# A change to a kernel

A Trainium2 kernel in Tile for eight cores. Each change is traced through the code before it is run; then its result is given, and at the end why.

## The inputs

From the reference program:

~~~python
kernel_name = 'mk_macaron_d1_jaxref_r8_1d2403'
_drawn_inputs = setup_float32
def setup_float32(seed: int=0):
    np.random.seed(seed)
    _w = jnp.asarray
    def _L0_attn_setup():
        import jax, jax.numpy as jnp
        import numpy as np
        FP32_EPS = 1.1920929e-07
        def rms_norm(x):
            return x * jax.lax.rsqrt(jnp.mean(x * x, axis=-1, keepdims=True) + FP32_EPS)
        key = jax.random.key(0)
        k1, k2, k3, k4 = jax.random.split(key, 4)
        n_embd, n_qkv = (128, 128)
        B, T = (4, 1024)
        def casted_init(k, out_f, in_f):
            s = 3.0 ** 0.5 * in_f ** (-0.5)
            return jax.random.uniform(k, (out_f, in_f), jnp.float32, -s, s)
        return {'x': jax.random.normal(k1, (B, T, n_embd), jnp.float32), 'w_qkv': casted_init(k2, 3 * n_qkv, n_embd), 'w_swiglu': casted_init(k3, 2 * n_embd, n_qkv), 'w_out': casted_init(k4, n_embd, n_embd)}
    _L0_attn_in = _L0_attn_setup()
    def _L0_ffn_setup():
        import jax, jax.numpy as jnp
        import numpy as np
        B, S, D, F, E, NS, K = (2, 128, 128, 512, 8, 8, 2)
        FS = F // NS
        key = jax.random.key(0)
        ks = jax.random.split(key, 8)
        scale = 0.02
        return {'hidden_states': jax.random.normal(ks[0], (B, S, D), jnp.float32), 'gate_W': jax.random.normal(ks[1], (E, D), jnp.float32) * scale, 'w1_e': jax.random.normal(ks[2], (E, D, F), jnp.float32) * scale, 'w3_e': jax.random.normal(ks[3], (E, D, F), jnp.float32) * scale, 'w2_e': jax.random.normal(ks[4], (E, F, D), jnp.float32) * scale, 'w1_s': jax.random.normal(ks[5], (NS, D, FS), jnp.float32) * scale, 'w3_s': jax.random.normal(ks[6], (NS, D, FS), jnp.float32) * scale, 'w2_s': jax.random.normal(ks[7], (NS, FS, D), jnp.float32) * scale}
    _L0_ffn_in = _L0_ffn_setup()
    _d = {'L0_attn_x': _L0_attn_in['x'], 'L0_attn_w_qkv': _L0_attn_in['w_qkv'], 'L0_attn_w_swiglu': _L0_attn_in['w_swiglu'], 'L0_attn_w_out': _L0_attn_in['w_out'], 'L0_ffn_gate_W': _L0_ffn_in['gate_W'], 'L0_ffn_w1_e': _L0_ffn_in['w1_e'], 'L0_ffn_w3_e': _L0_ffn_in['w3_e'], 'L0_ffn_w2_e': _L0_ffn_in['w2_e'], 'L0_ffn_w1_s': _L0_ffn_in['w1_s'], 'L0_ffn_w3_s': _L0_ffn_in['w3_s'], 'L0_ffn_w2_s': _L0_ffn_in['w2_s']}
    _x0 = _d['L0_attn_x']
    _d['L0_attn_x'] = jax.random.normal(jax.random.fold_in(jax.random.key(0), 1), (16, 256, 128), dtype=_x0.dtype)
    del _x0
    return _d
def setup_float32(seed=0):
    import zlib
    import numpy as np
    out = dict(_drawn_inputs(seed))
    spreads = {}
    factors = {'L0_attn_w_qkv': 5.879,
     'L0_attn_w_swiglu': 5.195,
     'L0_attn_w_out': 5.105,
     'L0_ffn_gate_W': 8.0,
     'L0_ffn_w1_e': 8.0,
     'L0_ffn_w3_e': 8.0,
     'L0_ffn_w2_e': 8.0,
     'L0_ffn_w1_s': 8.0,
     'L0_ffn_w3_s': 8.0,
     'L0_ffn_w2_s': 8.0}
    for name, (base, spread) in spreads.items():
        noise = np.random.default_rng([zlib.crc32(name.encode()), seed]).standard_normal(out[name].shape)
        drawn = base * np.exp(spread * noise) if base else spread * noise
        out[name] = jnp.asarray(drawn.astype(out[name].dtype))
    for name, factor in factors.items():
        out[name] = (out[name] * factor).astype(out[name].dtype)
    return out
def setup_inputs():
    return {k: jnp.asarray(v).astype(jnp.bfloat16) for k, v in setup_float32(0).items()}
~~~

## The kernel

This version passes the check below.

~~~python
import math
from concourse import mybir
F32 = mybir.dt.float32
BF16 = mybir.dt.bfloat16
ACT = mybir.ActivationFunctionType
ALU = mybir.AluOpType
EPS = 1e-5
EPS2 = 1.1920929e-07
NCH = 4
NB = {"h": 2, "u": 2, "acc": 1, "m": 3}
OFF = (3, 6)
PE, AC, DV, PL = "PE", "Activation", "DVE", "Pool"
SEND = {PE: 0.21, AC: 0.17, DV: 0.18, PL: 0.10, "DMA": 0.0}
class Op:
    __slots__ = ("eng", "dur", "fn", "deps", "prio", "alloc", "frees", "end", "pending", "ready", "users", "at")
class Sched:
    def __init__(self):
        self.ops = []
    def add(self, eng, dur, fn, deps=(), prio=0.0, alloc=None, frees=(), at=0.0):
        op = Op()
        op.eng, op.dur, op.fn, op.prio = eng, dur, fn, (prio, len(self.ops))
        op.deps = [d for d in deps if d is not None]
        op.alloc, op.frees, op.end, op.users, op.at = alloc, list(frees), None, [], at
        op.ready = at
        op.pending = len(op.deps)
        for d in op.deps:
            d.users.append(op)
        self.ops.append(op)
        return op
    def run(self):
        free = {k: [0.0] * n for k, n in NB.items()}
        clock = {PE: 0.0, AC: 0.0, DV: 0.0, PL: 0.0}
        pool = {e: [o for o in self.ops if o.eng == e and o.pending == 0] for e in clock}
        order = []
        left = len(self.ops)
        while left:
            best = None
            for e, ops in pool.items():
                t = clock[e]
                for o in ops:
                    s = max(t, o.ready)
                    if o.alloc:
                        if not free[o.alloc]:
                            continue
                        s = max(s, min(free[o.alloc]))
                    key = (s, o.prio)
                    if best is None or key < best[0]:
                        best = (key, o, s)
            assert best is not None, "no operation can start"
            _, o, s = best
            pool[o.eng].remove(o)
            o.end = s + o.dur
            clock[o.eng] = o.end
            if o.alloc:
                free[o.alloc].remove(min(free[o.alloc]))
            for k in o.frees:
                free[k].append(o.end + SEND[o.eng])
            for u in o.users:
                lag = SEND[o.eng] if (o.eng != PE or u.eng != PE) else 0.0
                if o.eng == u.eng and o.eng in (AC, DV):
                    lag = 0.13
                if u.eng == PL and o.eng != PL:
                    lag += 0.05
                u.ready = max(u.ready, o.end + lag)
                u.pending -= 1
                if u.pending == 0:
                    pool[u.eng].append(u)
            order.append((s, len(order), o))
            left -= 1
        for _, _, o in order:
            o.fn()
        return max(clock.values())
def input_shard_spec():
    return {"L0_attn_x": (("core_a", "core_b", "hbm"), None, None)}
def kernel(tc, ins, outs):
    nc = tc.nc
    x_in = ins["L0_attn_x"]
    out = outs[0]
    with (
        tc.sbuf_pool(name="const", bufs=1) as cp,
        tc.sbuf_pool(name="work", bufs=8) as wp,
        tc.sbuf_pool(name="hot", bufs=20) as hp,
        tc.psum_pool(name="psh", bufs=NB["h"]) as ph,
        tc.psum_pool(name="psu", bufs=NB["u"]) as pu,
        tc.psum_pool(name="psa", bufs=NB["acc"]) as pa,
        tc.psum_pool(name="psm", bufs=NB["m"]) as pm,
    ):
        xb = cp.tile([128, NCH, 128], BF16, name="xb")
        xv = x_in.rearrange("s (j p) d -> p (s j) d", p=128)
        nc.sync.dma_start(out=xb[:, 0:1], in_=xv[:, 0:1])
        gw_r = cp.tile([8, 128], BF16, name="gw_r")
        nc.sync.dma_start(out=gw_r[:], in_=ins["L0_ffn_gate_W"][:, :])
        w1s = cp.tile([128, 8, 64], BF16, name="w1s")
        w3s = cp.tile([128, 8, 64], BF16, name="w3s")
        w2s = cp.tile([128, 4, 128], BF16, name="w2s")
        nc.sync.dma_start(out=w1s[:], in_=ins["L0_ffn_w1_s"].rearrange("n d f -> d n f"))
        nc.sync.dma_start(out=w3s[:], in_=ins["L0_ffn_w3_s"].rearrange("n d f -> d n f"))
        nc.sync.dma_start(out=xb[:, 1:4], in_=xv[:, 1:4])
        nc.sync.dma_start(out=w2s[:], in_=ins["L0_ffn_w2_s"].rearrange("n f d -> (n f) d").rearrange("(p c) d -> p c d", c=4))
        w1g, w3g, w2g = {}, {}, {}
        wdram = (ins["L0_ffn_w1_e"], ins["L0_ffn_w3_e"], ins["L0_ffn_w2_e"])
        watt_r = cp.tile([128, 6, 128], BF16, name="watt_r")
        for e in range(8):
            t1 = cp.tile([128, 512], BF16, name=f"w1_{e}")
            t3 = cp.tile([128, 512], BF16, name=f"w3_{e}")
            t2 = cp.tile([128, 4, 128], BF16, name=f"w2_{e}")
            nc.sync.dma_start(out=t1[:], in_=wdram[0][e])
            nc.sync.dma_start(out=t3[:], in_=wdram[1][e])
            nc.sync.dma_start(out=t2[:], in_=wdram[2][e].rearrange("(p c) d -> p c d", c=4))
            w1g[e], w3g[e], w2g[e] = t1, t3, t2
        nc.sync.dma_start(out=watt_r[:, 0:3], in_=ins["L0_attn_w_qkv"].rearrange("(c p) d -> p c d", p=128))
        nc.sync.dma_start(out=watt_r[:, 3:5], in_=ins["L0_attn_w_swiglu"].rearrange("(c p) d -> p c d", p=128))
        nc.sync.dma_start(out=watt_r[:, 5], in_=ins["L0_attn_w_out"][:, :])
        ident = cp.tile([128, 128], BF16, name="ident")
        triu = cp.tile([128, 128], BF16, name="triu")
        ones = cp.tile([128, 128], BF16, name="ones")
        nc.vector.memset(ones[:], 1.0)
        nc.gpsimd.affine_select(out=ident[:], in_=ones[:], pattern=[[-1, 128]], compare_op=ALU.is_equal, fill=0.0, base=0, channel_multiplier=1)
        negh = cp.tile([128, 2], F32, name="negh")
        nc.vector.memset(negh[:], -0.5)
        neg1 = cp.tile([128, 8], F32, name="neg1")
        nc.vector.memset(neg1[:], -1.0)
        qkeps = cp.tile([128, 2], F32, name="qkeps")
        nc.vector.memset(qkeps[:, 0:1], 4.0 * EPS2)
        nc.vector.memset(qkeps[:, 1:2], 16.0 * EPS2)
        nc.gpsimd.affine_select(out=triu[:], in_=ones[:], pattern=[[1, 128]], compare_op=ALU.is_ge, fill=0.0, base=0, channel_multiplier=-1)
        gw_ps = pm.tile([128, 8], BF16, name="m")
        nc.tensor.transpose(gw_ps[:], gw_r[:], ident[:8, :8])
        gwT = cp.tile([128, 8], BF16, name="gwT")
        nc.vector.tensor_copy(gwT[:], gw_ps[:])
        nc.vector.tensor_scalar(out=w2s[:], in0=w2s[:], scalar1=0.03125, scalar2=None, op0=ALU.mult)
        S = Sched()
        T = {}
        def tl(pool, shape, dt, name):
            return pool.tile(shape, dt, name=name)
        def vop(eng, dur, key, pool, shape, dt, emit, deps, prio, tag=None, **kw):
            def fn():
                if key is not None:
                    T[key] = pool.tile(shape, dt, name=tag or key)
                emit()
            return S.add(eng, dur, fn, deps, prio, **kw)
        def stats(k, x, extra, prio, deps):
            n = 2 if extra else 1
            def f1():
                T[k + "st"] = wp.tile([128, 6], F32, name="st")
                nc.vector.bn_stats(T[k + "st"][:], x())
            o1 = S.add(DV, 0.202, f1, deps, prio)
            def f2():
                T[k + "mv"] = wp.tile([128, 2], F32, name="mv")
                nc.vector.bn_aggr(T[k + "mv"][:], T[k + "st"][:])
            o2 = S.add(DV, 0.075, f2, [o1], prio)
            def f3():
                mv = T[k + "mv"]
                ve = T[k + "ve"] = wp.tile([128, 2], F32, name="ve")
                nc.vector.tensor_scalar(out=ve[:, 0:1], in0=mv[:, 1:2], scalar1=EPS, scalar2=None, op0=ALU.add)
                if extra:
                    nc.vector.tensor_scalar(out=ve[:, 1:2], in0=mv[:, 1:2], scalar1=1.0 + EPS2, scalar2=EPS2 * EPS, op0=ALU.mult, op1=ALU.add)
            o3 = S.add(DV, 0.07 * n, f3, [o2], prio)
            def f4():
                rs = T[k + "rs"] = wp.tile([128, 2], F32, name="rs")
                nc.gpsimd.tensor_tensor(out=rs[:, 0:n], in0=T[k + "ve"][:, 0:n], in1=negh[:, 0:n], op=ALU.pow)
            return S.add(PL, 0.345 + 0.16 * n, f4, [o3], prio)
        def transposed(k, src, prio, deps):
            def f1():
                T[k + "ps"] = pm.tile([128, 128], BF16, name="m")
                nc.tensor.transpose(T[k + "ps"][:], src(), ident[:])
            o1 = S.add(PE, 0.066, f1, deps, prio, alloc="m")
            def f2():
                T[k] = cp.tile([128, 128], BF16, name=k)
                nc.scalar.copy(out=T[k][:], in_=T[k + "ps"][:])
            return S.add(AC, 0.158, f2, [o1], prio, frees=["m"])
        def prep(k, x, prio, deps):
            o = stats(k, x, False, prio, deps)
            def f():
                T[k + "xn"] = wp.tile([128, 128], BF16, name="xn")
                nc.vector.tensor_scalar(out=T[k + "xn"][:], in0=x(), scalar1=T[k + "mv"][:, 0:1], scalar2=T[k + "rs"][:, 0:1], op0=ALU.subtract, op1=ALU.mult)
            oxn = S.add(DV, 0.256, f, [o], prio)
            oT = transposed(k + "xnT", lambda: T[k + "xn"][:], prio, [oxn])
            def f():
                T[k + "lg"] = pm.tile([128, 8], F32, name="m")
                nc.tensor.matmul(T[k + "lg"][:], lhsT=T[k + "xnT"][:], rhs=gwT[:], start=True, stop=True)
            o = S.add(PE, 0.03, f, [oT], prio, alloc="m")
            def f():
                lg = T[k + "lg"]
                mx = T[k + "mx"] = wp.tile([128, 8], F32, name="mx")
                nc.vector.max(out=mx[:], in_=lg[:])
                z = T[k + "z"] = wp.tile([128, 8], F32, name="z")
                nc.vector.tensor_scalar(out=z[:], in0=lg[:], scalar1=mx[:, 0:1], scalar2=-0.5, op0=ALU.subtract, op1=ALU.mult)
                mk = T[k + "mk"] = wp.tile([128, 8], F32, name="mk")
                nc.vector.tensor_scalar(out=mk[:], in0=lg[:], scalar1=mx[:, 1:2], scalar2=0.25, op0=ALU.is_ge, op1=ALU.mult)
            o = S.add(DV, 0.5, f, [o], prio, frees=["m"])
            def f():
                t = T[k + "t"] = wp.tile([128, 8], F32, name="t")
                nc.scalar.activation(out=t[:], in_=T[k + "z"][:], func=ACT.Tanh)
            o = S.add(AC, 0.1, f, [o], prio)
            def f():
                a = wp.tile([128, 8], F32, name="a")
                nc.vector.tensor_scalar(out=a[:], in0=T[k + "t"][:], scalar1=1.0, scalar2=None, op0=ALU.add)
                r = wp.tile([128, 8], F32, name="r")
                nc.vector.reciprocal(r[:], a[:])
                ex = wp.tile([128, 8], F32, name="ex")
                sm = wp.tile([128, 1], F32, name="sm")
                nc.vector.scalar_tensor_tensor(out=ex[:], in0=r[:], scalar=2.0, in1=neg1[:], op0=ALU.mult, op1=ALU.add, accum_out=sm[:])
                rsm = wp.tile([128, 1], F32, name="rsm")
                nc.vector.reciprocal(rsm[:], sm[:])
                gt = T[k + "gt"] = wp.tile([128, 8], BF16, name="gt")
                nc.vector.scalar_tensor_tensor(out=gt[:], in0=ex[:], scalar=rsm[:, 0:1], in1=T[k + "mk"][:], op0=ALU.mult, op1=ALU.mult)
            o = S.add(DV, 1.0, f, [o], prio)
            xo_ = []
            for eg in range(2):
                def f(eg=eg):
                    if eg == 0:
                        T[k + "xg"] = cp.tile([128, 8, 128], BF16, name=k + "xg")
                    dg = T[k + f"dg{eg}"] = wp.tile([128, 4, 128], BF16, name="dg")
                    nc.gpsimd.tensor_tensor(
                        out=dg[:],
                        in0=ident[:].unsqueeze(1).broadcast_to([128, 4, 128]),
                        in1=T[k + "gt"][:, eg * 4:eg * 4 + 4].unsqueeze(2).broadcast_to([128, 4, 128]),
                        op=ALU.mult)
                o1 = S.add(PL, 0.995, f, [o], prio)
                def f(eg=eg):
                    ps = T[k + f"xgp{eg}"] = pm.tile([128, 4, 128], F32, name="m")
                    nc.tensor.matmul(ps[:], lhsT=T[k + "xn"][:], rhs=T[k + f"dg{eg}"][:], start=True, stop=True)
                o2 = S.add(PE, 0.263, f, [o1], prio, alloc="m")
                def f(eg=eg):
                    nc.scalar.copy(out=T[k + "xg"][:, eg * 4:eg * 4 + 4], in_=T[k + f"xgp{eg}"][:])
                xo_.append(S.add(AC, 0.478, f, [o2], prio, frees=["m"]))
            return oT, xo_
        w1sf = w1s[:].rearrange("p n f -> p (n f)")
        w3sf = w3s[:].rearrange("p n f -> p (n f)")
        st = {"step": 0, "prevS": None}
        def ffn(k, oT, oxg, wat):
            ostart = None
            for b in range(9):
                e = b - 1
                p = 1000.0 + st["step"]
                st["step"] += 1
                if e < 0:
                    w1, w3, w2 = w1sf, w3sf, w2s
                else:
                    w1, w3, w2 = w1g[e][:], w3g[e][:], w2g[e]
                w1 = w1.rearrange("p (q c) -> p c q", c=4)
                w3 = w3.rearrange("p (q c) -> p c q", c=4)
                kk = f"{k}_{b}"
                at = wat[b]
                def f(kk=kk, w1=w1):
                    h = T[kk + "h"] = ph.tile([128, 4, 128], F32, name="h")
                    for c in range(4):
                        nc.tensor.matmul(h[:, c], lhsT=w1[:, c], rhs=T[k + "xnT"][:], start=True, stop=True)
                oh = S.add(PE, 0.263, f, [oT], p, alloc="h", at=at)
                def f(kk=kk, w3=w3, e=e):
                    u = T[kk + "u"] = pu.tile([128, 4, 128], F32, name="u")
                    mv3 = T[k + "xnT"][:] if e < 0 else T[k + "xg"][:, e]
                    for c in range(4):
                        nc.tensor.matmul(u[:, c], lhsT=w3[:, c], rhs=mv3, start=True, stop=True)
                ou = S.add(PE, 0.263, f, [oT, oh, None if e < 0 else oxg[e // 4]], p, alloc="u", at=at + 0.4)
                def f(kk=kk):
                    sg = T[kk + "sg"] = hp.tile([128, 4, 128], BF16, name="sg")
                    nc.scalar.activation(out=sg[:], in_=T[kk + "h"][:], func=ACT.Silu)
                osg = S.add(AC, 0.478, f, [oh], p, frees=["h"])
                if b in OFF:
                    def f(kk=kk):
                        uc = T[kk + "uc"] = hp.tile([128, 4, 128], BF16, name="uc")
                        nc.scalar.copy(out=uc[:], in_=T[kk + "u"][:])
                    ouc = S.add(AC, 0.478, f, [ou], p, frees=["u"])
                    def f(kk=kk):
                        g = T[kk + "g"] = hp.tile([128, 4, 128], BF16, name="g")
                        nc.gpsimd.tensor_tensor(out=g[:], in0=T[kk + "sg"][:], in1=T[kk + "uc"][:], op=ALU.mult)
                    og = S.add(PL, 0.98, f, [osg, ouc], p)
                else:
                    def f(kk=kk):
                        g = T[kk + "g"] = hp.tile([128, 4, 128], BF16, name="g")
                        nc.vector.tensor_tensor(out=g[:], in0=T[kk + "sg"][:], in1=T[kk + "u"][:], op=ALU.mult)
                    og = S.add(DV, 0.602, f, [osg, ou], p, frees=["u"])
                def f(kk=kk, w2=w2, b=b):
                    if b == 0:
                        T[k + "acc"] = pa.tile([128, 128], F32, name="acc")
                    for c in range(4):
                        nc.tensor.matmul(T[k + "acc"][:], lhsT=T[kk + "g"][:, c], rhs=w2[:, c], start=b == 0 and c == 0, stop=b == 8 and c == 3)
                st["prevS"] = S.add(PE, 0.263, f, [og, st["prevS"]], p, alloc="acc" if b == 0 else None, at=at + 0.8)
            return st["prevS"]
        watt = cp.tile([128, 6, 128], BF16, name="watt")
        def load_watt(at):
            def f():
                wps = T["wps"] = pm.tile([128, 6, 128], BF16, name="m")
                for i in range(6):
                    nc.tensor.transpose(wps[:, i], watt_r[:, i], ident[:])
            o = S.add(PE, 0.4, f, [], 50.0, alloc="m", at=at)
            def f():
                nc.scalar.copy(out=watt[:], in_=T["wps"][:])
            return S.add(AC, 0.7, f, [o], 50.0, frees=["m"])
        wqkvT = watt[:, 0:3].rearrange("p a b -> p (a b)")
        owkv = {}
        def attn(k, ch, prio, ox1, ow):
            x1 = lambda: T[k + "x1"][:]
            o = stats(k + "A", x1, True, prio, [ox1])
            def f():
                hr = T[k + "hr"] = wp.tile([128, 128], BF16, name="hr")
                nc.vector.tensor_scalar(out=hr[:], in0=x1(), scalar1=T[k + "Amv"][:, 0:1], scalar2=T[k + "Ars"][:, 1:2], op0=ALU.subtract, op1=ALU.mult)
            ohr = S.add(DV, 0.256, f, [o], prio)
            def f():
                rs, mv = T[k + "Ars"], T[k + "Amv"]
                r1 = wp.tile([128, 1], F32, name="r1")
                nc.gpsimd.tensor_scalar(out=r1[:], in0=rs[:, 0:1], scalar1=1.0, scalar2=None, op0=ALU.add)
                mr = wp.tile([128, 1], F32, name="mr")
                nc.gpsimd.tensor_tensor(out=mr[:], in0=mv[:, 0:1], in1=rs[:, 0:1], op=ALU.mult)
                xl = T[k + "xl"] = wp.tile([128, 128], F32, name="xl")
                nc.gpsimd.tensor_scalar(out=xl[:], in0=x1(), scalar1=r1[:, 0:1], scalar2=mr[:, 0:1], op0=ALU.mult, op1=ALU.subtract)
            oxl = S.add(PL, 1.2, f, [o], prio + 0.9)
            ohT = transposed(k + "hrT", lambda: T[k + "hr"][:], prio, [ohr])
            def f():
                q = T[k + "qkv"] = pm.tile([128, 3, 128], F32, name="m")
                nc.tensor.matmul(q[:], lhsT=T[k + "hrT"][:], rhs=wqkvT, start=True, stop=True)
            oq = S.add(PE, 0.2, f, [ohT, ow], prio, alloc="m")
            def f():
                ss = T[k + "ss"] = wp.tile([128, 2], F32, name="ss")
                junk = wp.tile([128, 128], BF16, name="junk")
                for i in range(2):
                    nc.scalar.activation(out=junk[:], in_=T[k + "qkv"][:, i], func=ACT.Square, scale=(2.0, 4.0)[i] / math.sqrt(128.0), accum_out=ss[:, i:i + 1])
            o = S.add(AC, 0.5, f, [oq], prio)
            def f():
                v = T[k + "v"] = wp.tile([128, 128], BF16, name="v")
                nc.scalar.copy(out=v[:], in_=T[k + "qkv"][:, 2])
            ov_ = S.add(AC, 0.158, f, [oq], prio + 0.5)
            def f():
                se = T[k + "se"] = wp.tile([128, 2], F32, name="se")
                nc.vector.tensor_tensor(out=se[:], in0=T[k + "ss"][:], in1=qkeps[:], op=ALU.add)
            o = S.add(DV, 0.073, f, [o], prio)
            def f():
                rr = T[k + "rr"] = wp.tile([128, 2], F32, name="rr")
                nc.gpsimd.tensor_tensor(out=rr[:], in0=T[k + "se"][:], in1=negh[:], op=ALU.pow)
            o = S.add(PL, 0.665, f, [o], prio)
            def f():
                tk = T[k + "tk"] = wp.tile([128, 128], F32, name="tk")
                nc.scalar.activation(out=tk[:], in_=T[k + "qkv"][:, 1], func=ACT.Tanh, scale=T[k + "rr"][:, 1:2])
            otk = S.add(AC, 0.251, f, [o], prio)
            def f():
                tq = T[k + "tq"] = wp.tile([128, 128], F32, name="tq")
                nc.scalar.activation(out=tq[:], in_=T[k + "qkv"][:, 0], func=ACT.Tanh, scale=T[k + "rr"][:, 0:1])
            otq = S.add(AC, 0.251, f, [o, ov_], prio, frees=["m"])
            def f():
                a = T[k + "ea"] = wp.tile([128, 128], F32, name="ea")
                nc.vector.tensor_scalar(out=a[:], in0=T[k + "tk"][:], scalar1=-1.0, scalar2=1.0, op0=ALU.mult, op1=ALU.add)
            o = S.add(DV, 0.135, f, [otk], prio)
            def f():
                r = T[k + "er"] = wp.tile([128, 128], F32, name="er")
                nc.vector.reciprocal(r[:], T[k + "ea"][:])
            o = S.add(DV, 0.869, f, [o], prio)
            def f():
                s = T[k + "es"] = wp.tile([128, 128], F32, name="es")
                nc.vector.scalar_tensor_tensor(out=s[:], in0=T[k + "tk"][:], scalar=1.0, in1=T[k + "er"][:], op0=ALU.add, op1=ALU.mult)
            o = S.add(DV, 0.202, f, [o], prio)
            def f():
                wkv = T[f"wkv{ch}"] = cp.tile([128, 2, 128], BF16, name=f"wkv{ch}")
                s = T[k + "es"]
                nc.vector.tensor_tensor(out=wkv[:, 0], in0=s[:], in1=s[:], op=ALU.mult)
            o = S.add(DV, 0.202, f, [o], prio)
            def f():
                wkv = T[f"wkv{ch}"]
                nc.vector.tensor_tensor(out=wkv[:, 1], in0=wkv[:, 0], in1=T[k + "v"][:], op=ALU.mult)
            o = S.add(DV, 0.14, f, [o, ov_], prio)
            owkv[ch] = o
            def f():
                c_ps = T[k + "c"] = pm.tile([128, 2, 128], F32, name="m")
                if ch % 2:
                    nc.tensor.matmul(c_ps[:], lhsT=ones[:], rhs=T[f"wkv{ch - 1}"][:], start=True, stop=False)
                nc.tensor.matmul(c_ps[:], lhsT=triu[:], rhs=T[f"wkv{ch}"][:], start=ch % 2 == 0, stop=True)
            oc = S.add(PE, 0.262 if ch % 2 else 0.131, f, [o, owkv[ch - 1] if ch % 2 else None], prio, alloc="m")
            def f():
                d = T[k + "d"] = wp.tile([128, 128], F32, name="d")
                nc.vector.tensor_scalar(out=d[:], in0=T[k + "c"][:, 0], scalar1=1e-6, scalar2=None, op0=ALU.add)
            o = S.add(DV, 0.198, f, [oc], prio)
            def f():
                rd = T[k + "rd"] = wp.tile([128, 128], F32, name="rd")
                nc.vector.reciprocal(rd[:], T[k + "d"][:])
            o = S.add(DV, 0.869, f, [o], prio)
            def f():
                zz = T[k + "zz"] = wp.tile([128, 128], F32, name="zz")
                nc.vector.scalar_tensor_tensor(out=zz[:], in0=T[k + "tq"][:], scalar=1.0, in1=T[k + "rd"][:], op0=ALU.add, op1=ALU.mult)
            o = S.add(DV, 0.202, f, [o, otq], prio)
            def f():
                y = T[k + "y"] = wp.tile([128, 128], BF16, name="y")
                nc.vector.scalar_tensor_tensor(out=y[:], in0=T[k + "zz"][:], scalar=0.5, in1=T[k + "c"][:, 1], op0=ALU.mult, op1=ALU.mult)
            o = S.add(DV, 0.202, f, [o], prio, frees=["m"])
            o = transposed(k + "yT", lambda: T[k + "y"][:], prio, [o])
            def f():
                uv = T[k + "uv"] = pm.tile([128, 2, 128], F32, name="m")
                for i in (1, 0):
                    nc.tensor.matmul(uv[:, i], lhsT=watt[:, 3 + i], rhs=T[k + "yT"][:], start=True, stop=True)
            ouv = S.add(PE, 0.131, f, [o], prio, alloc="m")
            def f():
                sg = T[k + "sgA"] = wp.tile([128, 128], BF16, name="sgA")
                nc.scalar.activation(out=sg[:], in_=T[k + "uv"][:, 1], func=ACT.Silu)
            o = S.add(AC, 0.158, f, [ouv], prio)
            def f():
                p = T[k + "pA"] = wp.tile([128, 128], BF16, name="pA")
                nc.vector.tensor_tensor(out=p[:], in0=T[k + "sgA"][:], in1=T[k + "uv"][:, 0], op=ALU.mult)
            o = S.add(DV, 0.202, f, [o], prio, frees=["m"])
            def f():
                ps = T[k + "o"] = pm.tile([128, 128], F32, name="m")
                nc.tensor.matmul(ps[:], lhsT=T[k + "pA"][:], rhs=watt[:, 5], start=True, stop=True)
            o = S.add(PE, 0.066, f, [o], prio, alloc="m")
            def f():
                x2 = T[k + "x2"] = cp.tile([128, 128], F32, name=k + "x2")
                nc.vector.tensor_tensor(out=x2[:], in0=T[k + "xl"][:], in1=T[k + "o"][:], op=ALU.add)
            return S.add(DV, 0.202, f, [o, oxl], prio, frees=["m"])
        LOAD0 = 2.9
        wat1 = [LOAD0 + 1.3] + [LOAD0 + 1.6 + 1.13 * (e + 1) for e in range(8)]
        wat0 = [0.0] * 9
        pr, o2 = {}, {}
        for ch in range(NCH):
            pr[ch] = prep(f"a{ch}", lambda ch=ch: xb[:, ch], float(ch) if ch == 0 else 100.0 + ch, [S.add(DV, 0.01, lambda: None, [], 0.0, at=2.0 if ch == 0 else 4.0)])
        ow = load_watt(LOAD0 + 11.5)
        for ch in range(NCH):
            oS = ffn(f"a{ch}", *pr[ch], wat1)
            k = f"c{ch}"
            def f(ch=ch, k=k):
                x1 = T[k + "x1"] = wp.tile([128, 128], F32, name="x1")
                nc.vector.tensor_tensor(out=x1[:], in0=xb[:, ch], in1=T[f"a{ch}acc"][:], op=ALU.add)
            ox1 = S.add(DV, 0.202, f, [oS], 10.0, frees=["acc"])
            ox2 = attn(k, ch, 20.0 + ch, ox1, ow)
            o2[ch] = (ox2, prep(f"b{ch}", lambda k=k: T[k + "x2"][:], 20.0 + ch, [ox2]))
        xo = cp.tile([128, NCH, 128], BF16, name="xo")
        every = [cp.tile([128, 8, 128], BF16, name=f"ev{s}") for s in range(NCH)]
        incs = []
        ov = out.rearrange("(r s) (j p) d -> s j p r d", s=2, j=2)
        for ch in range(NCH):
            oS = ffn(f"b{ch}", *o2[ch][1], wat0)
            def f(ch=ch):
                nc.vector.tensor_tensor(out=xo[:, ch], in0=T[f"c{ch}x2"][:], in1=T[f"b{ch}acc"][:], op=ALU.add)
            oxo = S.add(DV, 0.202, f, [oS], 10.0, frees=["acc"])
            def f(ch=ch):
                cc = T["cc"]
                cc.remote_dma_broadcast_einops(every[ch][:], xo[:, ch], remote_sem=cc.sems[ch], repeat="R p f -> S p R f")
                cc.wait_inc(cc.sems[ch], 16, acquire=[every[ch][:]])
                nc.sync.dma_start(out=ov[ch // 2, ch % 2], in_=every[ch][:])
            S.add(PL, 0.1, f, [oxo], 10.0)
        with tc.collective(replica_groups=[list(range(8))], shared_outs=[e[:] for e in every], sems=NCH) as cc:
            T["cc"] = cc
            with tc.manual_schedule(engines={mybir.EngineType.PE, mybir.EngineType.Activation, mybir.EngineType.DVE, mybir.EngineType.Pool}):
                print("estimated", S.run())
~~~

## The check

Each version is built for the chip and then run in the instruction-level simulator with its race detector on. The run must end, and the outputs must be finite and agree with the reference within bounds. A version can fail by a data race, a semaphore race, a deadlock, NaN or inf, wrong values, a read of memory that it has not written, or a refusal by the build. The simulator fills memory that was never written with NaN and refuses most reads of bytes that still belong to an earlier tile. Tile gives a tile its slot at its first write; tiles of one tag take their slots in the order in which the code first writes them, while other ready work may be reordered; a deadlock over slots is found when the kernel is built.

## Change 1, to the kernel above

~~~diff
--- before.py
+++ after.py
@@ -7,21 +7,22 @@
 EPS = 1e-5
 EPS2 = 1.1920929e-07
 NCH = 4
-NB = {"h": 2, "u": 2, "acc": 1, "m": 3}
+NB = {"h": 2, "u": 2, "acc": 2, "m": 2}
 OFF = (3, 6)
-PE, AC, DV, PL = "PE", "Activation", "DVE", "Pool"
-SEND = {PE: 0.21, AC: 0.17, DV: 0.18, PL: 0.10, "DMA": 0.0}
+PE, AC, DV, PL, SP = "PE", "Activation", "DVE", "Pool", "SP"
+WINDOW = 0.06
+SEND = {PE: 0.21, AC: 0.17, DV: 0.18, PL: 0.10, SP: 0.0}
 class Op:
-    __slots__ = ("eng", "dur", "fn", "deps", "prio", "alloc", "frees", "end", "pending", "ready", "users", "at")
+    __slots__ = ("eng", "dur", "fn", "deps", "prio", "alloc", "group", "frees", "end", "pending", "ready", "users", "at", "lag", "name")
 class Sched:
     def __init__(self):
         self.ops = []
-    def add(self, eng, dur, fn, deps=(), prio=0.0, alloc=None, frees=(), at=0.0):
+    def add(self, eng, dur, fn, deps=(), prio=0.0, alloc=None, frees=(), at=0.0, lag=0.0, group=None, name=None):
         op = Op()
         op.eng, op.dur, op.fn, op.prio = eng, dur, fn, (prio, len(self.ops))
         op.deps = [d for d in deps if d is not None]
         op.alloc, op.frees, op.end, op.users, op.at = alloc, list(frees), None, [], at
-        op.ready = at
+        op.ready, op.lag, op.group, op.name = at, lag, group, name
         op.pending = len(op.deps)
         for d in op.deps:
             d.users.append(op)
@@ -29,30 +30,39 @@
         return op
     def run(self):
         free = {k: [0.0] * n for k, n in NB.items()}
-        clock = {PE: 0.0, AC: 0.0, DV: 0.0, PL: 0.0}
+        clock = {PE: 0.0, AC: 0.0, DV: 0.0, PL: 0.0, SP: 0.0}
         pool = {e: [o for o in self.ops if o.eng == e and o.pending == 0] for e in clock}
+        groups = set()
         order = []
         left = len(self.ops)
         while left:
             best = None
             for e, ops in pool.items():
                 t = clock[e]
+                cand = []
                 for o in ops:
                     s = max(t, o.ready)
-                    if o.alloc:
+                    if o.alloc and o.group not in groups:
                         if not free[o.alloc]:
                             continue
                         s = max(s, min(free[o.alloc]))
-                    key = (s, o.prio)
-                    if best is None or key < best[0]:
-                        best = (key, o, s)
+                    cand.append((s, o.prio, o))
+                if not cand:
+                    continue
+                lim = min(c[0] for c in cand) + WINDOW
+                s, p, o = min((c for c in cand if c[0] <= lim), key=lambda c: (c[1], c[0]))
+                key = (s, p)
+                if best is None or key < best[0]:
+                    best = (key, o, s)
             assert best is not None, "no operation can start"
             _, o, s = best
             pool[o.eng].remove(o)
             o.end = s + o.dur
             clock[o.eng] = o.end
-            if o.alloc:
+            if o.alloc and o.group not in groups:
                 free[o.alloc].remove(min(free[o.alloc]))
+                if o.group is not None:
+                    groups.add(o.group)
             for k in o.frees:
                 free[k].append(o.end + SEND[o.eng])
             for u in o.users:
@@ -61,7 +71,7 @@
                     lag = 0.13
                 if u.eng == PL and o.eng != PL:
                     lag += 0.05
-                u.ready = max(u.ready, o.end + lag)
+                u.ready = max(u.ready, o.end + lag + o.lag)
                 u.pending -= 1
                 if u.pending == 0:
                     pool[u.eng].append(u)
@@ -127,7 +137,14 @@
         gw_ps = pm.tile([128, 8], BF16, name="m")
         nc.tensor.transpose(gw_ps[:], gw_r[:], ident[:8, :8])
         gwT = cp.tile([128, 8], BF16, name="gwT")
-        nc.vector.tensor_copy(gwT[:], gw_ps[:])
+        nc.vector.tensor_scalar(out=gwT[:], in0=gw_ps[:], scalar1=0.5, scalar2=None, op0=ALU.mult)
+        e_hi = cp.tile([2, 128], BF16, name="e_hi")
+        e_df = cp.tile([2, 1], F32, name="e_df")
+        epsr = cp.tile([2, 128], BF16, name="epsr")
+        nc.vector.memset(e_hi[:], 1e-6)
+        nc.vector.tensor_scalar(out=e_df[:], in0=e_hi[:, 0:1], scalar1=-1.0, scalar2=1e-6, op0=ALU.mult, op1=ALU.add)
+        nc.vector.tensor_scalar(out=epsr[:], in0=ones[0:2, :], scalar1=e_df[:, 0:1], scalar2=None, op0=ALU.mult)
+        nc.vector.memset(epsr[0:1, :], 1e-6)
         nc.vector.tensor_scalar(out=w2s[:], in0=w2s[:], scalar1=0.03125, scalar2=None, op0=ALU.mult)
         S = Sched()
         T = {}
@@ -184,53 +201,64 @@
                 lg = T[k + "lg"]
                 mx = T[k + "mx"] = wp.tile([128, 8], F32, name="mx")
                 nc.vector.max(out=mx[:], in_=lg[:])
-                z = T[k + "z"] = wp.tile([128, 8], F32, name="z")
-                nc.vector.tensor_scalar(out=z[:], in0=lg[:], scalar1=mx[:, 0:1], scalar2=-0.5, op0=ALU.subtract, op1=ALU.mult)
+            omx = S.add(DV, 0.08, f, [o], prio)
+            def f():
+                t = T[k + "t"] = wp.tile([128, 8], F32, name="t")
+                nc.scalar.activation(out=t[:], in_=T[k + "lg"][:], func=ACT.Tanh, scale=-1.0, bias=T[k + "mx"][:, 0:1])
+            o = S.add(AC, 0.12, f, [omx], prio)
+            def f():
                 mk = T[k + "mk"] = wp.tile([128, 8], F32, name="mk")
-                nc.vector.tensor_scalar(out=mk[:], in0=lg[:], scalar1=mx[:, 1:2], scalar2=0.25, op0=ALU.is_ge, op1=ALU.mult)
-            o = S.add(DV, 0.5, f, [o], prio, frees=["m"])
-            def f():
-                t = T[k + "t"] = wp.tile([128, 8], F32, name="t")
-                nc.scalar.activation(out=t[:], in_=T[k + "z"][:], func=ACT.Tanh)
-            o = S.add(AC, 0.1, f, [o], prio)
-            def f():
-                a = wp.tile([128, 8], F32, name="a")
+                nc.vector.tensor_scalar(out=mk[:], in0=T[k + "lg"][:], scalar1=T[k + "mx"][:, 1:2], scalar2=0.25, op0=ALU.is_ge, op1=ALU.mult)
+            omk = S.add(DV, 0.09, f, [omx, o], prio, frees=["m"])
+            def f():
+                a = T[k + "a"] = wp.tile([128, 8], F32, name="a")
                 nc.vector.tensor_scalar(out=a[:], in0=T[k + "t"][:], scalar1=1.0, scalar2=None, op0=ALU.add)
-                r = wp.tile([128, 8], F32, name="r")
-                nc.vector.reciprocal(r[:], a[:])
-                ex = wp.tile([128, 8], F32, name="ex")
-                sm = wp.tile([128, 1], F32, name="sm")
-                nc.vector.scalar_tensor_tensor(out=ex[:], in0=r[:], scalar=2.0, in1=neg1[:], op0=ALU.mult, op1=ALU.add, accum_out=sm[:])
-                rsm = wp.tile([128, 1], F32, name="rsm")
-                nc.vector.reciprocal(rsm[:], sm[:])
+            o = S.add(DV, 0.07, f, [o], prio)
+            def f():
+                r = T[k + "r"] = wp.tile([128, 8], F32, name="r")
+                nc.vector.reciprocal(r[:], T[k + "a"][:])
+            o = S.add(DV, 0.119, f, [o], prio)
+            def f():
+                ex = T[k + "ex"] = wp.tile([128, 8], F32, name="ex")
+                sm = T[k + "sm"] = wp.tile([128, 1], F32, name="sm")
+                nc.vector.scalar_tensor_tensor(out=ex[:], in0=T[k + "r"][:], scalar=2.0, in1=neg1[:], op0=ALU.mult, op1=ALU.add, accum_out=sm[:])
+            o = S.add(DV, 0.15, f, [o], prio)
+            def f():
+                rsm = T[k + "rsm"] = wp.tile([128, 1], F32, name="rsm")
+                nc.vector.reciprocal(rsm[:], T[k + "sm"][:])
+            o = S.add(DV, 0.075, f, [o], prio)
+            def f():
                 gt = T[k + "gt"] = wp.tile([128, 8], BF16, name="gt")
-                nc.vector.scalar_tensor_tensor(out=gt[:], in0=ex[:], scalar=rsm[:, 0:1], in1=T[k + "mk"][:], op0=ALU.mult, op1=ALU.mult)
-            o = S.add(DV, 1.0, f, [o], prio)
+                nc.vector.scalar_tensor_tensor(out=gt[:], in0=T[k + "ex"][:], scalar=T[k + "rsm"][:, 0:1], in1=T[k + "mk"][:], op0=ALU.mult, op1=ALU.mult)
+            o = S.add(DV, 0.085, f, [o, omk], prio)
+            def f():
+                T[k + "gp"] = pm.tile([8, 128], BF16, name="m")
+                nc.tensor.transpose(T[k + "gp"][:], T[k + "gt"][:], ident[:])
+            o = S.add(PE, 0.066, f, [o], prio, alloc="m")
+            def f():
+                T[k + "gT"] = wp.tile([8, 128], BF16, name="gT")
+                nc.scalar.copy(out=T[k + "gT"][:], in_=T[k + "gp"][:])
+            o = S.add(AC, 0.158, f, [o], prio, frees=["m"])
+            def f():
+                T[k + "gb"] = cp.tile([128, 8, 128], BF16, name=k + "gb")
+                nc.sync.dma_start(out=T[k + "gb"][:].rearrange("p e t -> e p t"), in_=T[k + "gT"][:].unsqueeze(1).broadcast_to([8, 128, 128]))
+            o = S.add(SP, 0.4, f, [o], prio, lag=3.2)
             xo_ = []
             for eg in range(2):
                 def f(eg=eg):
                     if eg == 0:
                         T[k + "xg"] = cp.tile([128, 8, 128], BF16, name=k + "xg")
-                    dg = T[k + f"dg{eg}"] = wp.tile([128, 4, 128], BF16, name="dg")
+                    sl = slice(eg * 4, eg * 4 + 4)
                     nc.gpsimd.tensor_tensor(
-                        out=dg[:],
-                        in0=ident[:].unsqueeze(1).broadcast_to([128, 4, 128]),
-                        in1=T[k + "gt"][:, eg * 4:eg * 4 + 4].unsqueeze(2).broadcast_to([128, 4, 128]),
-                        op=ALU.mult)
-                o1 = S.add(PL, 0.995, f, [o], prio)
-                def f(eg=eg):
-                    ps = T[k + f"xgp{eg}"] = pm.tile([128, 4, 128], F32, name="m")
-                    nc.tensor.matmul(ps[:], lhsT=T[k + "xn"][:], rhs=T[k + f"dg{eg}"][:], start=True, stop=True)
-                o2 = S.add(PE, 0.263, f, [o1], prio, alloc="m")
-                def f(eg=eg):
-                    nc.scalar.copy(out=T[k + "xg"][:, eg * 4:eg * 4 + 4], in_=T[k + f"xgp{eg}"][:])
-                xo_.append(S.add(AC, 0.478, f, [o2], prio, frees=["m"]))
+                        out=T[k + "xg"][:, sl], in0=T[k + "gb"][:, sl],
+                        in1=T[k + "xnT"][:].unsqueeze(1).broadcast_to([128, 4, 128]), op=ALU.mult)
+                xo_.append(S.add(PL, 0.995, f, [o, oT], prio))
             return oT, xo_
         w1sf = w1s[:].rearrange("p n f -> p (n f)")
         w3sf = w3s[:].rearrange("p n f -> p (n f)")
         st = {"step": 0, "prevS": None}
         def ffn(k, oT, oxg, wat):
-            ostart = None
+            oS = []
             for b in range(9):
                 e = b - 1
                 p = 1000.0 + st["step"]
@@ -272,13 +300,15 @@
                         g = T[kk + "g"] = hp.tile([128, 4, 128], BF16, name="g")
                         nc.vector.tensor_tensor(out=g[:], in0=T[kk + "sg"][:], in1=T[kk + "u"][:], op=ALU.mult)
                     og = S.add(DV, 0.602, f, [osg, ou], p, frees=["u"])
-                def f(kk=kk, w2=w2, b=b):
-                    if b == 0:
+                def f(kk=kk, w2=w2):
+                    n = T.setdefault(k + "n", 0)
+                    if n == 0:
                         T[k + "acc"] = pa.tile([128, 128], F32, name="acc")
                     for c in range(4):
-                        nc.tensor.matmul(T[k + "acc"][:], lhsT=T[kk + "g"][:, c], rhs=w2[:, c], start=b == 0 and c == 0, stop=b == 8 and c == 3)
-                st["prevS"] = S.add(PE, 0.263, f, [og, st["prevS"]], p, alloc="acc" if b == 0 else None, at=at + 0.8)
-            return st["prevS"]
+                        nc.tensor.matmul(T[k + "acc"][:], lhsT=T[kk + "g"][:, c], rhs=w2[:, c], start=n == 0 and c == 0, stop=n == 8 and c == 3)
+                    T[k + "n"] = n + 1
+                oS.append(S.add(PE, 0.263, f, [og], p, alloc="acc", group=k, at=at + 0.8))
+            return oS
         watt = cp.tile([128, 6, 128], BF16, name="watt")
         def load_watt(at):
             def f():
@@ -347,14 +377,9 @@
                 nc.vector.reciprocal(r[:], T[k + "ea"][:])
             o = S.add(DV, 0.869, f, [o], prio)
             def f():
-                s = T[k + "es"] = wp.tile([128, 128], F32, name="es")
-                nc.vector.scalar_tensor_tensor(out=s[:], in0=T[k + "tk"][:], scalar=1.0, in1=T[k + "er"][:], op0=ALU.add, op1=ALU.mult)
-            o = S.add(DV, 0.202, f, [o], prio)
-            def f():
                 wkv = T[f"wkv{ch}"] = cp.tile([128, 2, 128], BF16, name=f"wkv{ch}")
-                s = T[k + "es"]
-                nc.vector.tensor_tensor(out=wkv[:, 0], in0=s[:], in1=s[:], op=ALU.mult)
-            o = S.add(DV, 0.202, f, [o], prio)
+                nc.scalar.activation(out=wkv[:, 0], in_=T[k + "er"][:], func=ACT.Square, scale=2.0, bias=neg1[:, 0:1])
+            o = S.add(AC, 0.251, f, [o], prio)
             def f():
                 wkv = T[f"wkv{ch}"]
                 nc.vector.tensor_tensor(out=wkv[:, 1], in0=wkv[:, 0], in1=T[k + "v"][:], op=ALU.mult)
@@ -364,16 +389,13 @@
                 c_ps = T[k + "c"] = pm.tile([128, 2, 128], F32, name="m")
                 if ch % 2:
                     nc.tensor.matmul(c_ps[:], lhsT=ones[:], rhs=T[f"wkv{ch - 1}"][:], start=True, stop=False)
-                nc.tensor.matmul(c_ps[:], lhsT=triu[:], rhs=T[f"wkv{ch}"][:], start=ch % 2 == 0, stop=True)
-            oc = S.add(PE, 0.262 if ch % 2 else 0.131, f, [o, owkv[ch - 1] if ch % 2 else None], prio, alloc="m")
-            def f():
-                d = T[k + "d"] = wp.tile([128, 128], F32, name="d")
-                nc.vector.tensor_scalar(out=d[:], in0=T[k + "c"][:, 0], scalar1=1e-6, scalar2=None, op0=ALU.add)
-            o = S.add(DV, 0.198, f, [oc], prio)
+                nc.tensor.matmul(c_ps[:], lhsT=triu[:], rhs=T[f"wkv{ch}"][:], start=ch % 2 == 0, stop=False)
+                nc.tensor.matmul(c_ps[:, 0], lhsT=ones[0:2, :], rhs=epsr[:], start=False, stop=True)
+            oc = S.add(PE, 0.33 if ch % 2 else 0.2, f, [o, owkv[ch - 1] if ch % 2 else None], prio, alloc="m")
             def f():
                 rd = T[k + "rd"] = wp.tile([128, 128], F32, name="rd")
-                nc.vector.reciprocal(rd[:], T[k + "d"][:])
-            o = S.add(DV, 0.869, f, [o], prio)
+                nc.vector.reciprocal(rd[:], T[k + "c"][:, 0])
+            o = S.add(DV, 0.869, f, [oc], prio)
             def f():
                 zz = T[k + "zz"] = wp.tile([128, 128], F32, name="zz")
                 nc.vector.scalar_tensor_tensor(out=zz[:], in0=T[k + "tq"][:], scalar=1.0, in1=T[k + "rd"][:], op0=ALU.add, op1=ALU.mult)
@@ -403,7 +425,7 @@
             def f():
                 x2 = T[k + "x2"] = cp.tile([128, 128], F32, name=k + "x2")
                 nc.vector.tensor_tensor(out=x2[:], in0=T[k + "xl"][:], in1=T[k + "o"][:], op=ALU.add)
-            return S.add(DV, 0.202, f, [o, oxl], prio, frees=["m"])
+            return S.add(DV, 0.202, f, [o, oxl], prio, frees=["m"], name=f"x2 {ch}")
         LOAD0 = 2.9
         wat1 = [LOAD0 + 1.3] + [LOAD0 + 1.6 + 1.13 * (e + 1) for e in range(8)]
         wat0 = [0.0] * 9
@@ -417,7 +439,7 @@
             def f(ch=ch, k=k):
                 x1 = T[k + "x1"] = wp.tile([128, 128], F32, name="x1")
                 nc.vector.tensor_tensor(out=x1[:], in0=xb[:, ch], in1=T[f"a{ch}acc"][:], op=ALU.add)
-            ox1 = S.add(DV, 0.202, f, [oS], 10.0, frees=["acc"])
+            ox1 = S.add(DV, 0.202, f, oS, 10.0, frees=["acc"], name=f"x1 {ch}")
             ox2 = attn(k, ch, 20.0 + ch, ox1, ow)
             o2[ch] = (ox2, prep(f"b{ch}", lambda k=k: T[k + "x2"][:], 20.0 + ch, [ox2]))
         xo = cp.tile([128, NCH, 128], BF16, name="xo")
@@ -428,7 +450,7 @@
             oS = ffn(f"b{ch}", *o2[ch][1], wat0)
             def f(ch=ch):
                 nc.vector.tensor_tensor(out=xo[:, ch], in0=T[f"c{ch}x2"][:], in1=T[f"b{ch}acc"][:], op=ALU.add)
-            oxo = S.add(DV, 0.202, f, [oS], 10.0, frees=["acc"])
+            oxo = S.add(DV, 0.202, f, oS, 10.0, frees=["acc"], name=f"xo {ch}")
             def f(ch=ch):
                 cc = T["cc"]
                 cc.remote_dma_broadcast_einops(every[ch][:], xo[:, ch], remote_sem=cc.sems[ch], repeat="R p f -> S p R f")
@@ -437,5 +459,5 @@
             S.add(PL, 0.1, f, [oxo], 10.0)
         with tc.collective(replica_groups=[list(range(8))], shared_outs=[e[:] for e in every], sems=NCH) as cc:
             T["cc"] = cc
-            with tc.manual_schedule(engines={mybir.EngineType.PE, mybir.EngineType.Activation, mybir.EngineType.DVE, mybir.EngineType.Pool}):
+            with tc.manual_schedule(engines={mybir.EngineType.PE, mybir.EngineType.Activation, mybir.EngineType.DVE, mybir.EngineType.Pool, mybir.EngineType.SP}):
                 print("estimated", S.run())
~~~

### Trace

1. The diff, in order.
- `NB`: acc 1 to 2, m 3 to 2. SP becomes a scheduled engine. `WINDOW`, `group`, `lag` and `name` enter `Sched`.
- Setup: `gwT` is scaled by 0.5; `e_hi`, `e_df` and `epsr` are new.
- `prep`: the gate chain is split into ops. The `dg` matmuls are replaced by a transpose `gp` (tag m), a copy `gT` [8,128], an SP DMA into `gb` [128,8,128], and a Pool multiply into `xg`.
- `ffn`: second matmuls lose their mutual order; `n` picks start and stop.
- `attn`: `es` is gone, a ScalarE Square writes `wkv[:, 0]`, and `d` is replaced by an eps matmul.
- `oS` is a list; SP joins `manual_schedule`.

2. PSUM space. h 2 + u 2 + acc 2 + m 2 = 8 banks. The largest m tile is `[128, 3, 128]` F32, 1536 bytes; `wps` is 6×128×2 = 1536 bytes. All eight banks are used, and every tile fits one.

3. Can m with two slots block itself? Holders: transposes (freed by their copy), `lg` (max, tanh, mk), `gp`, `qkv` (until `otq`), `c` (until `y`), `uv`, `o`, `wps`. None needs a second m tile before its own freeing op. `y` needs `otq`, which reads `qkv`, already emitted before `c`. `free` gains a slot only when the freeing op has been selected, so emission order has the release first.
- Does each freeing op come after every reader? For `lg`: `omk = S.add(DV, 0.09, f, [omx, o], ...)` waits for both max and tanh. For `qkv`: `otk` has the same dependency as `otq` and the lower index, so it is picked first, with `WINDOW` too.

4. acc groups. The first matmul of a group takes a slot and the other eight find `o.group` in `groups`. First trip n=0: `T[k + "acc"]` is made and c=0 has start. Middle trip n=4: neither flag. Last trip n=8, c=3: stop. The order in which fn runs is the selection order, so n matches PE program order, and the Trainium skill's PSUM page says matmuls write in issue order. `x1` and `xo` depend on all nine. Two open groups have separate tiles, hence separate banks, so one group's start does not clear the other's bits.
- Could two held groups wait on an unstarted third? An a group needs no acc of another group; a b group cannot start before its own a group, and any earlier chunk its attention uses, have finished. No cycle.

5. Hidden slots: `hot` has 20 per tag and is not counted by `Sched`. The `xg` tiles come later now, by the DMA's 0.4 + 3.2. How many `sg` can pile up before a u that releases them? a0's transpose ends near 5 and its `xg` near 13. ScalarE has about 8 us, less about 1.6 for copies and tanh, so about 13 Silu ops at 0.478; the four shared steps need no `xg` and release theirs. About 10 stay open. A cycle would need Silu 21 stalled and then further h tiles ahead of the first u on PE, so above 20. For b chunks nine steps each arrive staggered. An estimate, not a proof; the margin is fair.
- `wp` has 8 per tag: `a`, `r`, `ex`, `sm`, `rsm`, `gT` have exactly eight preps. `st`, `mv`, `ve` and `rs` have 12 first writes, but the earliest ones are read long before the ninth.

6. Gate arithmetic. `lg` now holds L/2. `scale=-1.0, bias=mx[:, 0:1]` gives tanh((max−L)/2), which is what z = −0.5(L−max) gave. Scaling bf16 by 0.5 is exact, and `is_ge` compares equally scaled values. `ex` = 2/(1+t) − 1 is unchanged. `gt` needs `omk`, listed in `[o, omk]`. The bias is an F32 [128,1] operand written by `omx`.

7. Gate spread. `gp` [8,128] bf16 comes from `gt` [128,8] with `ident`; same dtype for a transpose. `gT[e,t]` goes to `gb[p,e,t]`, and `xg[p,e,t] = gb * xnT[p,t]`: the same bf16 product as the diagonal matmul, rounded once. Pool reads only SBUF: `gb`, `xnT`. `xo_` depends on the DMA and `oT`; Tile's own tracking supplies the semaphore.

8. The DMA's destination: `T[k + "gb"][:].rearrange("p e t -> e p t")`. Its dims are e (step 128 elements), p (one row, 128 times), t. The partition is dim 1. The Trainium skill's DMA page warns that an SBUF-side pattern whose non-leading dim steps whole partitions builds, runs and mis-addresses, since the DGE takes the partition from dim 0; it adds that the compiler back end rejects the plain transposed form, and exempts a destination walked through a DGE shape register. Which form this lowers to is not visible in the printed lines. If dims are taken in written order, most of `gb` would be unwritten or the build would refuse; if the pattern is walked flat, each element lands at `gb[p,e,t]` and all 128 partitions are covered. Source: 8 partitions, step 0 over 128, then 128 elements; a source may repeat. Element counts agree, 8×128×128. This stays open.

9. Attention. er = 1/(1−tk), and 2·er − 1 = (1+tk)/(1−tk), the old `es`; Square gives the same `wkv[:, 0]`. Bias `neg1[:, 0:1]` was written by memset to −1. The v product on VectorE depends on it and on `ov_`.
- eps: row 0 of `epsr` is bf16(1e-6) and row 1 is the residue; `ones[0:2, :]` as lhsT sums both into all 128 rows. Chunk 0: triu with start, then eps added on `c_ps[:, 0]`. Chunk 1: ones with start, triu, eps. Bits are set there, so it adds. No matmul with stop writes column block 1; the PSUM page says last_mm has no observable effect on hardware. VectorE's reciprocal reads one PSUM input.
- The final `epsr[0:1, :]` memset follows the full write on the same engine, ordered by Tile.

10. SP in the manual schedule. Output DMAs for ch are emitted on SP inside the Pool op; later `gb` DMAs sit behind them. Output ch 0 waits for all cores' ch 0 broadcasts, each of which, apart from the collective's ready signals, depends only on work emitted earlier on its own core. No cycle across cores. SBUF grows mainly by 16 KiB for `gb` and 2 KiB for `gT`, and loses mainly 8 KiB of `dg`, 4 KiB of `es` and 4 KiB of `d`; growth is small.

11. Weighing. Arithmetic, slots and groups close. The riskiest new access is the `gb` destination of step 8, closed only if the pattern is walked element by element; what speaks for it is the exact match of shapes and the complete coverage of `gb`. The stated warning is the main threat, as a refusal or bad data. The forecast leans narrowly to a pass.

Verdict before the run: it passes the check (chance of passing: 58 in 100).

### Result

The version was refused by the build.

~~~text
ValueError: I-394: neuron-cc cannot compile the DMA traced at kernel.py:292. Its destination access pattern on a0gb_393 is [[128, 8], [1024, 128], [1, 128]] ([step, count] in elements, after Bass reshaped it to match the other side), starting at element 0. Dim 0 has a step of 128, but dim 0 on SB visits partitions, which are 1024 elements apart in this tensor. To stay inside one partition, make that partition dim 0 with a count of 1 and put the steps in later dims, for example tile[p : p + 1, :].rearrange("o (a b) -> o a b", b=...). To visit several partitions, step a multiple of 1024 elements, or issue one DMA for each step of dim 0.
~~~

## Trying a fix

Step 8 found this fault and left it open. The message's [128, 8] is the expert step of `gb` placed in dim 0 by `rearrange("p e t -> e p t")`, while one partition row of `gb` is 8 × 128 = 1024 elements, so the partition walk [1024, 128] stands in dim 1. The spread must avoid that destination; 0/1 selector matmuls do so without a partition-broadcast SBUF source.

~~~diff
--- before.py
+++ after.py
@@ -146,4 +146,6 @@
         nc.vector.tensor_scalar(out=epsr[:], in0=ones[0:2, :], scalar1=e_df[:, 0:1], scalar2=None, op0=ALU.mult)
         nc.vector.memset(epsr[0:1, :], 1e-6)
+        sel = cp.tile([8, 8, 128], BF16, name="sel")
+        nc.vector.tensor_copy(sel[:], ident[:8, :8].unsqueeze(2).broadcast_to([8, 8, 128]))
         nc.vector.tensor_scalar(out=w2s[:], in0=w2s[:], scalar1=0.03125, scalar2=None, op0=ALU.mult)
         S = Sched()
@@ -239,11 +241,16 @@
                 T[k + "gT"] = wp.tile([8, 128], BF16, name="gT")
                 nc.scalar.copy(out=T[k + "gT"][:], in_=T[k + "gp"][:])
+                T[k + "gb"] = cp.tile([128, 8, 128], BF16, name=k + "gb")
             o = S.add(AC, 0.158, f, [o], prio, frees=["m"])
-            def f():
-                T[k + "gb"] = cp.tile([128, 8, 128], BF16, name=k + "gb")
-                nc.sync.dma_start(out=T[k + "gb"][:].rearrange("p e t -> e p t"), in_=T[k + "gT"][:].unsqueeze(1).broadcast_to([8, 128, 128]))
-            o = S.add(SP, 0.4, f, [o], prio, lag=3.2)
             xo_ = []
             for eg in range(2):
+                def f(eg=eg):
+                    ps = T[k + f"gbp{eg}"] = pm.tile([128, 4, 128], F32, name="m")
+                    for i in range(4):
+                        nc.tensor.matmul(ps[:, i], lhsT=sel[:, eg * 4 + i], rhs=T[k + "gT"][:], start=True, stop=True)
+                obp = S.add(PE, 0.263, f, [o], prio, alloc="m")
+                def f(eg=eg):
+                    nc.scalar.copy(out=T[k + "gb"][:, eg * 4:eg * 4 + 4], in_=T[k + f"gbp{eg}"][:])
+                ogb = S.add(AC, 0.478, f, [obp], prio, frees=["m"])
                 def f(eg=eg):
                     if eg == 0:
@@ -253,5 +260,5 @@
                         out=T[k + "xg"][:, sl], in0=T[k + "gb"][:, sl],
                         in1=T[k + "xnT"][:].unsqueeze(1).broadcast_to([128, 4, 128]), op=ALU.mult)
-                xo_.append(S.add(PL, 0.995, f, [o, oT], prio))
+                xo_.append(S.add(PL, 0.995, f, [ogb, oT], prio))
             return oT, xo_
         w1sf = w1s[:].rearrange("p n f -> p (n f)")
~~~

Each selector has ones only in row e, so its matmul puts gate e of token t on all 128 partitions, and the bf16 copy is exact. The refused DMA is gone. The new m tile fills one 2 KiB bank and is freed by its copy; `sel` adds 2 KiB per partition. The added load on two m slots, the `hot` tiles and the eps matmul may still expose another fault, but a pass is likelier. Chance of passing: 72 in 100.

The patched version passed the check.

The run confirms that the selector matmuls and ScalarE copies fill `gb` within the check's bounds and that two m slots suffice; it was not run on a chip, and the hunks were not tested apart. The patch cures the fault for the check. It gives up the SP DMA: the gate spread returns to TensorE and ScalarE with two PSUM tiles per `prep`, while the Pool multiply stays.

## Why change 1 failed

The deciding rule is that dim 0 of an SBUF-side pattern must be the partition dim, here with steps of whole rows. The Trainium skill's DMA page says the same: the partition comes from dim 0 only, and the compiler back end rejects the plain transposed form. Before the change, the gates reached `xg` through diagonal matmuls and PSUM copies, so no DMA had to spread them over partitions.

On a chip. The build refuses this version, so no program exists and nothing reaches a chip.

The trace in hindsight. Step 8 reached the fault and left it open; step 11 then let the wrong evidence decide. It took "the exact match of shapes and the complete coverage of `gb`" as support. Neither says which dim carries the partition: a permutation of the axes keeps the element count and the coverage, and the partition and token dims here both have size 128.

The exemption for a shape register had no support either: the printed call is a plain `nc.sync.dma_start` on a static tile, with no register in it. The shape and the rearrange alone settle the pattern, and it is the refused form.

Step 7 also treated `gb[p,e,t]` as already filled before step 8 had tested the destination. Step 3 says that `otk` has the same dependency as `otq`, but `otq` also waits for `ov_`. That can only make `otq` ready later, so the order that the step concludes still holds. This does not bear on the refusal.

The pass of the patched version bears out the two-slot m reasoning of step 3 for that version, whose gate spread takes m tiles where the refused one had a DMA.

To carry over. When a change rearranges the SBUF side of a DMA, write out its step and count per dim and check that dim 0 is the partition dim, stepping whole rows unless its count is 1, and that no later dim steps across partitions; equal element counts and full coverage do not make a transposed SBUF destination legal.
